# Start-up fills of the score stacks' constant rows and of the value ring's ones columns, spread over the Vector and GpSimd engines, with their semaphores

A Trainium2 kernel in raw Bass, reviewed for correctness before it was run.

## The reference

~~~python
import numpy as np
import jax
import jax.numpy as jnp
def _softmax(x, axis=-1):
    return jax.nn.softmax(x, axis=axis)
def _gelu(x):
    return jax.nn.gelu(x, approximate=True)
def _silu(x):
    return jax.nn.silu(x)
def _sigmoid(x):
    return jax.nn.sigmoid(x)
def _layernorm(x, axis=-1, eps=1e-05):
    m = jnp.mean(x, axis=axis, keepdims=True)
    v = jnp.var(x, axis=axis, keepdims=True)
    return (x - m) / jnp.sqrt(v + eps)
def _scatter_add(tgt, idx, src, axis=0):
    return tgt.at[idx].add(src)
def _segment_sum(src, seg, n):
    return jax.ops.segment_sum(src, seg, n)
kernel_name = 'mk_flamingo_gated_d1_seqx_r4_251a6f'
def setup_inputs(seed: int=0):
    np.random.seed(seed)
    _w = jnp.asarray
    def _rec_inputs():
        import jax
        import jax.numpy as jnp
        _rk = jax.random.key(seed)
        x = -0.0002928 + 1 * jax.random.normal(jax.random.fold_in(_rk, 1), (8, 512, 256), jnp.float32)
        _lenS = 512 - jax.random.randint(jax.random.fold_in(_rk, 7), (8,), 0, max(1, 512 // 4) + 1, jnp.int32)
        _lenS2 = 512 - jax.random.randint(jax.random.fold_in(_rk, 8), (8,), 0, max(1, 512 // 4) + 1, jnp.int32)
        _ctx_1024P = jax.random.normal(jax.random.fold_in(_rk, 11), (8, 16, 256), jnp.float32)
        _ctx_1024c = jax.random.dirichlet(jax.random.fold_in(_rk, 511), 0.3 * jnp.ones((16,), jnp.float32), (8, 512))
        _ctx_1024t = jnp.einsum('bsk,bkd->bsd', _ctx_1024c, _ctx_1024P)
        _ctx_1024t = _ctx_1024t * jax.lax.rsqrt(jnp.mean(jnp.square(_ctx_1024t)) + 1e-12) * 0.953939
        ctx_1024 = -1.39393e-06 + 0.999914 * (_ctx_1024t + 0.3 * jax.random.normal(jax.random.fold_in(_rk, 611), (8, 512, 256), jnp.float32))
        _validS = jnp.arange(512)[None, :] < _lenS[:, None]
        _validS2 = jnp.arange(512)[None, :] < _lenS2[:, None]
        _causal = jnp.tril(jnp.ones((512, 512), dtype=bool))
        mask_Bx1x1x4096_ff0 = jnp.where(jnp.ones((8, 1, 1, 1024), dtype=bool), 0.0, -1000000000.0).astype(jnp.float32)
        _g = jax.random.normal(jax.random.fold_in(_rk, 9001), (2, 1), jnp.float32)
        _g = jnp.sign(_g) * jnp.maximum(jnp.abs(_g), 1.0) + (_g == 0) * 1.0
        g_xattn = _g[0]
        g_ffn = _g[1]
        return (x, ctx_1024, mask_Bx1x1x4096_ff0, g_xattn, g_ffn)
    x, ctx_1024, mask_Bx1x1x4096_ff0, g_xattn, g_ffn = _rec_inputs()
    def _L0_xattn_setup():
        import jax, jax.numpy as jnp
        import numpy as np
        B, SQ, SE, H, NH = (2, 512, 512, 256, 16)
        HD = H // NH
        def _split_heads(x):
            b, s, _ = x.shape
            return x.reshape(b, s, NH, HD).transpose(0, 2, 1, 3)
        key = jax.random.key(seed)
        ks = jax.random.split(key, 8)
        s = 1.0 / np.sqrt(H)
        return {'hidden_states': jax.random.normal(ks[0], (B, SQ, H), jnp.float32), 'encoder_hidden_states': jax.random.normal(ks[1], (B, SE, H), jnp.float32), 'attention_mask': jnp.zeros((B, 1, 1, SQ + SE), jnp.float32), 'Wq': jax.random.normal(ks[2], (H, H), jnp.float32) * s, 'bq': jnp.zeros((H,), jnp.float32), 'Wk': jax.random.normal(ks[3], (H, H), jnp.float32) * s, 'bk': jnp.zeros((H,), jnp.float32), 'Wv': jax.random.normal(ks[4], (H, H), jnp.float32) * s, 'bv': jnp.zeros((H,), jnp.float32)}
    _L0_xattn_all = _L0_xattn_setup()
    _L0_xattn_in = {k: v for k, v in _L0_xattn_all.items() if k in ('Wq', 'bq', 'Wk', 'bk', 'Wv', 'bv')}
    del _L0_xattn_all
    def _L0_ffn_setup():
        import jax, jax.numpy as jnp
        import numpy as np
        E = 8
        K = 2
        D = 256
        F = 1024
        EPS = 1e-05
        def _layernorm(h, g, b):
            mu = h.mean(axis=-1, keepdims=True)
            var = ((h - mu) ** 2).mean(axis=-1, keepdims=True)
            return (h - mu) * jax.lax.rsqrt(var + EPS) * g[:, None, :] + b[:, None, :]
        key = jax.random.key(seed)
        ks = jax.random.split(key, 8)
        B, S = (2, 512)
        x = jax.random.normal(ks[0], (B, S, D), dtype=jnp.float32)
        Wr = jax.random.normal(ks[1], (D, E), dtype=jnp.float32) / np.sqrt(D)
        br = jnp.zeros((E,), dtype=jnp.float32)
        W1 = jax.random.normal(ks[2], (E, D, F), dtype=jnp.float32) / np.sqrt(D)
        b1 = jnp.zeros((E, F), dtype=jnp.float32)
        g1 = jnp.ones((E, F), dtype=jnp.float32)
        be1 = jnp.zeros((E, F), dtype=jnp.float32)
        W2 = jax.random.normal(ks[3], (E, F, D), dtype=jnp.float32) / np.sqrt(F)
        b2 = jnp.zeros((E, D), dtype=jnp.float32)
        g2 = jnp.ones((E, D), dtype=jnp.float32)
        be2 = jnp.zeros((E, D), dtype=jnp.float32)
        return {'x': x, 'Wr': Wr, 'br': br, 'W1': W1, 'b1': b1, 'g1': g1, 'be1': be1, 'W2': W2, 'b2': b2, 'g2': g2, 'be2': be2}
    _L0_ffn_all = _L0_ffn_setup()
    _L0_ffn_in = {k: v for k, v in _L0_ffn_all.items() if k in ('Wr', 'br', 'W1', 'b1', 'g1', 'be1', 'W2', 'b2', 'g2', 'be2')}
    del _L0_ffn_all
    return {'x': x, 'ctx_1024': ctx_1024, 'mask_Bx1x1x4096_ff0': mask_Bx1x1x4096_ff0, 'g_xattn': g_xattn, 'g_ffn': g_ffn, 'L0_xattn_Wq': _L0_xattn_in['Wq'], 'L0_xattn_bq': _L0_xattn_in['bq'], 'L0_xattn_Wk': _L0_xattn_in['Wk'], 'L0_xattn_bk': _L0_xattn_in['bk'], 'L0_xattn_Wv': _L0_xattn_in['Wv'], 'L0_xattn_bv': _L0_xattn_in['bv'], 'L0_ffn_Wr': _L0_ffn_in['Wr'], 'L0_ffn_br': _L0_ffn_in['br'], 'L0_ffn_W1': _L0_ffn_in['W1'], 'L0_ffn_b1': _L0_ffn_in['b1'], 'L0_ffn_g1': _L0_ffn_in['g1'], 'L0_ffn_be1': _L0_ffn_in['be1'], 'L0_ffn_W2': _L0_ffn_in['W2'], 'L0_ffn_b2': _L0_ffn_in['b2'], 'L0_ffn_g2': _L0_ffn_in['g2'], 'L0_ffn_be2': _L0_ffn_in['be2']}
def reference(x, ctx_1024, mask_Bx1x1x4096_ff0, g_xattn, g_ffn, L0_xattn_Wq, L0_xattn_bq, L0_xattn_Wk, L0_xattn_bk, L0_xattn_Wv, L0_xattn_bv, L0_ffn_Wr, L0_ffn_br, L0_ffn_W1, L0_ffn_b1, L0_ffn_g1, L0_ffn_be1, L0_ffn_W2, L0_ffn_b2, L0_ffn_g2, L0_ffn_be2):
    import jax
    import jax.numpy as jnp
    def _L0_xattn_ref(hidden_states, encoder_hidden_states, attention_mask, Wq, bq, Wk, bk, Wv, bv):
        import jax, jax.numpy as jnp
        import numpy as np
        B, SQ, SE, H, NH = (2, 512, 512, 256, 16)
        HD = H // NH
        def _split_heads(x):
            b, s, _ = x.shape
            return x.reshape(b, s, NH, HD).transpose(0, 2, 1, 3)
        all_hs = jnp.concatenate([hidden_states, encoder_hidden_states], axis=1)
        q = _split_heads(hidden_states @ Wq + bq)
        k = _split_heads(all_hs @ Wk + bk)
        v = _split_heads(all_hs @ Wv + bv)
        scores = jnp.einsum('bhqd,bhkd->bhqk', q, k) / jnp.sqrt(jnp.float32(HD))
        scores = scores + attention_mask
        probs = jax.nn.softmax(scores, axis=-1)
        ctx = jnp.einsum('bhqk,bhkd->bhqd', probs, v)
        ctx = ctx.transpose(0, 2, 1, 3).reshape(hidden_states.shape[0], hidden_states.shape[1], H)
        return ctx
    def _L0_ffn_ref(x, Wr, br, W1, b1, g1, be1, W2, b2, g2, be2):
        import jax, jax.numpy as jnp
        import numpy as np
        E = 8
        K = 2
        D = 256
        F = 1024
        EPS = 1e-05
        def _layernorm(h, g, b):
            mu = h.mean(axis=-1, keepdims=True)
            var = ((h - mu) ** 2).mean(axis=-1, keepdims=True)
            return (h - mu) * jax.lax.rsqrt(var + EPS) * g[:, None, :] + b[:, None, :]
        B, S, _ = x.shape
        xt = x.reshape(-1, D)
        logits = xt @ Wr + br
        p = jax.nn.softmax(logits, axis=-1)
        probs, idx = jax.lax.top_k(p, K)
        probs = probs / probs.sum(axis=-1, keepdims=True)
        h = jnp.einsum('td,edf->etf', xt, W1) + b1[:, None, :]
        h = _layernorm(jax.nn.relu(h), g1, be1)
        y = jnp.einsum('etf,efd->etd', h, W2) + b2[:, None, :]
        y = _layernorm(jax.nn.relu(y), g2, be2)
        gate = (jax.nn.one_hot(idx, E, dtype=x.dtype) * probs[..., None]).sum(axis=1)
        out = jnp.einsum('te,etd->td', gate, y)
        return out.reshape(B, S, D)
    x = x + jnp.tanh(g_xattn[0]) * _L0_xattn_ref(_layernorm(x, axis=-1), ctx_1024, mask_Bx1x1x4096_ff0, L0_xattn_Wq, L0_xattn_bq, L0_xattn_Wk, L0_xattn_bk, L0_xattn_Wv, L0_xattn_bv)
    x = x + jnp.tanh(g_ffn[0]) * _L0_ffn_ref(_layernorm(x, axis=-1), L0_ffn_Wr, L0_ffn_br, L0_ffn_W1, L0_ffn_b1, L0_ffn_g1, L0_ffn_be1, L0_ffn_W2, L0_ffn_b2, L0_ffn_g2, L0_ffn_be2)
    return x
_drawn_inputs = setup_inputs
def setup_inputs(seed=0):
    import zlib
    import numpy as np
    out = dict(_drawn_inputs(seed))
    spreads = {'L0_xattn_bq': (0.0, 0.1),
     'L0_xattn_bk': (0.0, 0.1),
     'L0_xattn_bv': (0.0, 0.1),
     'L0_ffn_br': (0.0, 0.1),
     'L0_ffn_b1': (0.0, 0.1),
     'L0_ffn_g1': (1.0, 0.2),
     'L0_ffn_be1': (0.0, 0.1),
     'L0_ffn_b2': (0.0, 0.1),
     'L0_ffn_g2': (1.0, 0.2),
     'L0_ffn_be2': (0.0, 0.1)}
    factors = {}
    for name, (base, spread) in spreads.items():
        noise = np.random.default_rng([zlib.crc32(name.encode()), seed]).standard_normal(out[name].shape)
        drawn = base * np.exp(spread * noise) if base else spread * noise
        out[name] = jnp.asarray(drawn.astype(out[name].dtype))
    for name, factor in factors.items():
        out[name] = (out[name] * factor).astype(out[name].dtype)
    return out
~~~

## The kernel before

This version passed the check below.

Parts that the change does not touch are left out, as marked.

~~~python
from contextlib import ExitStack
import concourse.bass as bass
from concourse import mybir
F32 = mybir.dt.float32
BF16 = mybir.dt.bfloat16
I32 = mybir.dt.int32
U32 = mybir.dt.uint32
ALU = mybir.AluOpType
ACT = mybir.ActivationFunctionType
AX = mybir.AxisListType
P = 128
B, S, D = 8, 512, 256
NH, HD = 16, 16
KEYS = 2 * S
GH = 4
G = NH // GH
KT = KEYS // P
QT = S // P
DC = D // P
UNITS = B * G
EPS = 1e-5
Q_PART = (0, 0, 1, 1, 0, 2)
K_PART = (0, 1, 0, 1, 2, 0)
PARTS = 3
PROD = len(Q_PART) * HD
R_MASK = PROD
R_MAX = R_MASK + PARTS
ROWS = R_MAX + PARTS
LOADS = 2 * len(Q_PART) + 1
E, F = 8, 1024
FC = F // P
HC = FC // 2
TOP = 2
TOKENS = B * S
TT = TOKENS // P
CONSTS = 4
SLOT_TILES = TOP * TOKENS // P + E - 1
LOOP_END = (SLOT_TILES - 4) // 2
def before(n, limit):
    return isinstance(n, int) and n < limit
def beyond(j):
    return isinstance(j, int) and j >= SLOT_TILES
def carve(region, at, shape, dt=F32):
    n = 1
    for d in shape[1:]:
        n *= d
    cols = n * (2 if dt == BF16 else 4) // 4
    v = region[0:shape[0], at:at + cols]
    if dt != F32:
        v = v.bitcast(dt)
    if len(shape) == 2:
        return v
    names = "abcdefgh"[:len(shape) - 1]
    return v.rearrange(f"p ({' '.join(names)}) -> p {' '.join(names)}", **dict(zip(names, shape[1:])))
def flamingo_kernel(nc, x, ctx_in, mask, g_xattn, g_ffn, Wq, bq, Wk, bk, Wv, bv,
                    Wr, br, W1, b1, g1, be1, W2, b2, g2, be2, out):
    with ExitStack() as ctx:
        def sb(name, shape, dt=F32):
            return ctx.enter_context(nc.sbuf_tensor(name, shape, dt))
        def sem(name):
            return ctx.enter_context(nc.semaphore(name))
        def dram(name, shape, dt=F32):
            return nc.dram_tensor(name, shape, dt, kind="Internal").ap()
        q_parts = dram("q_parts", (B, PARTS, D, S), BF16)
        k_parts = dram("k_parts", (B, PARTS, D, KEYS), BF16)
        mask_parts = dram("mask_parts", (PARTS, B, KEYS), BF16)
        acc_d = dram("acc_d", (TOKENS + P, D))
        xn2_d = dram("xn2_d", (TOKENS, D))
        big = sb("big", [P, E * (DC * F + FC * D)])
        mid = sb("mid", [P, E * F])
        small = sb("small", [P, 4864])
        q_stack = carve(big, 0, [P, G, GH, S], BF16)
        k_stack = carve(big, 4096, [P, G, GH, KEYS], BF16)
        probs = carve(big, 12288, [P, 2, GH, S])
        v_ring = carve(big, 16384, [P, G, KT, GH, 32])
        v_all = carve(big, 20480, [P, KT, D])
        all_t = carve(big, 22528, [P, DC, KEYS])
# ... lines 78 to 82 left out
        x_res = carve(small, 0, [P, QT, D])
        o_sb = carve(small, 1024, [P, S])
        ctx_n = carve(small, 1536, [P, QT, GH * HD])
        xn2 = carve(small, 1792, [P, QT, D])
        xn2_t = carve(small, 2816, [P, DC, S])
        wq, wk, wv = (carve(big, 30208 + 512 * i, [P, DC, D]) for i in range(3))
        wr = sb("wr", [P, DC, E]); b_r = sb("b_r", [P, E])
        logits = carve(small, 4352, [P, TT, E])
        gf_raw = sb("gf_raw", [P, 1]); gf_tanh = sb("gf_tanh", [P, 1])
        b_q = sb("b_q", [P, DC]); b_qs = sb("b_qs", [P, DC]); b_k = sb("b_k", [P, DC])
        b_v = carve(small, 4096, [P, D])
        ident = sb("ident", [P, P])
        g_raw = sb("g_raw", [P, 1]); g_tanh = sb("g_tanh", [P, 1])
        stat1 = sb("stat1", [P, QT, 6]); mv1 = sb("mv1", [P, QT, 2]); rstd1 = sb("rstd1", [P, QT])
        minus_half = sb("minus_half", [P, QT]); zero = sb("zero", [P, 1])
        stat2 = sb("stat2", [P, QT, 6]); mv2 = sb("mv2", [P, QT, 2]); rstd2 = sb("rstd2", [P, QT])
        m_half = carve(big, 31744, [P, 2, GH * QT * 2]); m_row = carve(big, 31808, [P, GH * QT])
        m_neg = carve(big, 31824, [GH * QT, P]); m_rest = carve(big, 31952, [GH * QT, P])
        m_parts = carve(big, 32080, [GH * QT, PARTS, P], BF16)
        r_sum = sb("r_sum", [P, QT, GH]);
        mk = carve(big, 32272, [64, P]); mk_rest = carve(big, 32400, [64, P]); mk_parts = carve(big, 32528, [64, PARTS, P], BF16)
        ps_t = ctx.enter_context(nc.psum_tensor("ps_t", [P, GH, S], F32))
        ps_s = ctx.enter_context(nc.psum_tensor("ps_s", [P, 2, S], F32))
        ps_o = ctx.enter_context(nc.psum_tensor("ps_o", [P, S], F32))
        ps_m = ctx.enter_context(nc.psum_tensor("ps_m", [P, S], F32))
        x_loaded = sem("x_loaded"); c_loaded = sem("c_loaded"); w_loaded = sem("w_loaded")
        const_ready = sem("const_ready"); ident_zero = sem("ident_zero"); bq_scaled = sem("bq_scaled"); bv_scaled = sem("bv_scaled"); res_biased = sem("res_biased"); g_ready = sem("g_ready")
        mask_loaded = sem("mask_loaded"); mask_step = sem("mask_step"); mask_stored = sem("mask_stored")
        stats1 = sem("stats1"); agg1 = sem("agg1"); rstd1_step = sem("rstd1_step"); x_normed = sem("x_normed")
        t_ready = sem("t_ready"); t_evac = sem("t_evac")
        qk_ready = sem("qk_ready"); qk_evac = sem("qk_evac"); qk_split = sem("qk_split"); parts_stored = [sem(f"parts_stored{h}") for h in range(2)]
        v_ready = sem("v_ready"); v_evac = sem("v_evac"); v_copied = sem("v_copied")
        stack_loaded = [sem(f"stack_loaded{g}") for g in range(G)]
        s_ready = sem("s_ready"); s_used = sem("s_used"); m_reduced = sem("m_reduced")
        m_ready = sem("m_ready"); m_evac = sem("m_evac"); m_split = sem("m_split")
        max_loaded = [sem(f"max_loaded{g}") for g in range(G)]
        st_ready = sem("st_ready"); exp_done = sem("exp_done"); pv_done = sem("pv_done")
        o_copied = sem("o_copied"); o_ready = sem("o_ready"); o_recip = sem("o_recip"); o_evac = sem("o_evac")
        res_loaded = sem("res_loaded"); x1_added = sem("x1_added")
        stats2 = sem("stats2"); agg2 = sem("agg2"); rstd2_step = sem("rstd2_step"); x1_normed = sem("x1_normed")
        x1_stored = sem("x1_stored"); xn2_stored = sem("xn2_stored")
        l_ready = sem("l_ready"); l_evac = sem("l_evac"); r_ready = sem("r_ready"); r_evac = sem("r_evac")
        ones_ready = sem("ones_ready"); ones_set = sem("ones_set");
        x_v = x.rearrange("b (t p) d -> b p t d", p=P)
        c_v = ctx_in.rearrange("b (t p) d -> b p t d", p=P)
        xn2_v = xn2_d.rearrange("(b t p) d -> b p t d", t=QT, p=P)
        x1_v = acc_d[0:TOKENS, :].rearrange("(b t p) d -> b p t d", t=QT, p=P)
        PLAN = {0: ["T0"], 1: ["M", "T1"], 2: ["O", "T2"], 3: ["T3"], 4: ["Q0"], 5: ["Q1"], 6: ["Q2"],
                7: ["Q3"], 8: ["Q4"], 9: ["M", "Q5"], 10: ["O"], 11: ["V0"], 12: ["V1"], 13: ["V2"], 14: ["V3"],
                17: ["M"], 18: ["O"], 19: ["L0"], 20: ["L1"], 22: ["R"], 25: ["M"], 26: ["O"]}
        def plan(step, first, last):
            for use in PLAN.get(step, []):
                if use[0] in "TQV" and last:
                    continue
                if use == "M" and last and step >= 24:
                    continue
                if first and (use == "O" and step < 8 or use[0] in "LR"):
                    continue
                yield use
        def third_bank(step, first, last):
            return not list(plan(step, first, last)) and not (last and step >= 16)
        w1_sb = carve(big, 0, [P, E, DC, F])
        w2_sb = carve(big, E * DC * F, [P, E, FC, D])
        b1_bc = carve(mid, 0, [P, E, F])
        h_sb = carve(small, 0, [P, 2, F])
        ht_sb = carve(small, 2048, [P, FC, P])
        x_sb = carve(small, 3072, [P, 2, D])
        xt_sb = carve(small, 3584, [P, 2, DC, P])
        y_sb = carve(small, 4096, [P, 3, D])
        late = sb("late", [P, 3 * E * D])
        g2_bc, be2_bc, b2_bc = (carve(late, i * E * D, [P, E, D]) for i in range(3))
        is_lane = carve(late, 0, [P, 2, TOP, QT, P])
        in_tile = carve(late, 2048, [P, 2, TOP, QT, SLOT_TILES])
        slot_of = carve(late, 3200, [P, 2, TOP, QT, 2, SLOT_TILES])
        gb_rows = carve(small, 3840, [E * FC, 2, P])
        g1_t = sb("g1_t", [P, 2, E * FC])
        h_stat = sb("h_stat", [P, 2, 6]); h_mv = sb("h_mv", [P, 2, 2]); h_rstd = sb("h_rstd", [P, 2])
        y_stat = sb("y_stat", [P, 6]); y_mv = sb("y_mv", [P, 2]); y_rstd = sb("y_rstd", [P, 1])
        ra, rb, rc, one1, one2, base_a, base_b = (carve(small, 256 * i, [P, TT, E]) for i in range(7))
        rank = carve(small, 1792, [P, E]); rank_i = carve(small, 1800, [P, E], I32)
        step_f = carve(small, 1808, [P, TT]); step_i = carve(small, 1840, [P, TT], I32)
        slot_f = carve(small, 1872, [P, SLOT_TILES]); slot_i = carve(small, 1952, [P, SLOT_TILES], I32)
        top1, top2, den, best = (carve(small, 2048 + 32 * i, [P, TT]) for i in range(4))
        tiles_e, start_a, start_b, count_e = (carve(small, 2176 + 8 * i, [P, E]) for i in range(4))
        more = carve(small, 2304, [P, E, TT])
# ... lines 168 to 640 left out
        def _(sp):
# ... lines 642 to 652 left out
            def load_stack(b, g):
                for r in range(len(Q_PART)):
                    h0 = g * GH * HD
                    src = q_parts[b, Q_PART[r], h0:h0 + GH * HD, :].rearrange("(h d) t -> d h t", d=HD)
                    sp.dma_start(q_stack[r * HD:(r + 1) * HD, g, :, :], src).then_inc(stack_loaded[g], 16)
                    src = k_parts[b, K_PART[r], h0:h0 + GH * HD, :].rearrange("(h d) t -> d h t", d=HD)
                    sp.dma_start(k_stack[r * HD:(r + 1) * HD, g, :, :], src).then_inc(stack_loaded[g], 16)
                src = mask_parts[:, b, :].unsqueeze(1).to_broadcast((PARTS, GH, KEYS))
                sp.dma_start(k_stack[R_MASK:R_MAX, g, :, :], src).then_inc(stack_loaded[g], 16)
            def load_max(b, g):
                sp.wait_ge(m_split, 4 * (G * b + g + 1))
                for j in range(PARTS):
                    sp.dma_start(q_stack[R_MAX + j:R_MAX + j + 1, g, :, :].rearrange("o h (t q) -> o (h t) q", q=P),
                                 m_parts[:, j, :]).then_inc(max_loaded[g], 16)
            def batch(b, first=False, last=False):
# ... lines 668 to 707 left out
                    sp.wait_ge(max_loaded[3], 16 * PARTS * B)
                    load_w2(7)
                    sp.wait_ge(st_ready, 2 * KT * (G * b + 3))
                    load_w1(4)
                if not last:
                    sp.wait_ge(st_ready, 2 * KT * (G * b + 2))
                    load_stack(b + 1, 1)
                    load_max(b + 1, 0)
                    sp.wait_ge(st_ready, 2 * KT * (G * b + 3))
                    load_stack(b + 1, 2)
            def store_x1(b):
                sp.wait_ge(x1_added, G * (b + 1))
                sp.dma_start(x1_v[b], x_res[:, :, :]).then_inc(x1_stored, 16)
                sp.wait_ge(x1_normed, QT * (b + 1))
                sp.dma_start(xn2_v[b], xn2[:, :, :]).then_inc(xn2_stored, 16)
                sp.wait_ge(x1_stored, 16 * (b + 1))
            def load_next(b):
                if isinstance(b, int) and b >= B:
                    return
                load_x(b)
            sp.dma_start(mk[:, :], mask.rearrange("b o n (k c) -> (b o n k) c", c=P)).then_inc(mask_loaded, 16)
            load_x(0)
            for w, t in ((Wq, wq), (Wk, wk), (Wv, wv)):
                sp.dma_start(t[:, :, :], w.rearrange("(c p) n -> p c n", p=P)).then_inc(w_loaded, 16)
            sp.dma_start(b_q[:, :], bq.rearrange("(c p) -> p c", p=P), allow_slow_non_contiguous=True).then_inc(w_loaded, 16)
            sp.dma_start(b_k[:, :], bk.rearrange("(c p) -> p c", p=P), allow_slow_non_contiguous=True).then_inc(w_loaded, 16)
            sp.dma_start(b_v[:, :], bv.partition_broadcast(P)).then_inc(w_loaded, 16)
            sp.dma_start(g_raw[:, :], g_xattn.partition_broadcast(P)).then_inc(w_loaded, 16)
            sp.dma_start(wr[:, :, :], Wr.rearrange("(c p) e -> p c e", p=P)).then_inc(w_loaded, 16)
            sp.dma_start(b_r[:, :], br.partition_broadcast(P)).then_inc(w_loaded, 16)
            sp.dma_start(gf_raw[:, :], g_ffn.partition_broadcast(P)).then_inc(w_loaded, 16)
            sp.dma_start(gb_rows[:, 0, :], g1.rearrange("e (c p) -> (e c) p", p=P)).then_inc(gb_loaded, 16)
            sp.dma_start(gb_rows[:, 1, :], be1.rearrange("e (c p) -> (e c) p", p=P)).then_inc(gb_loaded, 16)
            sp.wait_ge(mask_step, 4)
            sp.dma_start(mask_parts.rearrange("j b (k c) -> (b k) j c", c=P), mk_parts[:, :, :]).then_inc(mask_stored, 16)
            sp.wait_ge(t_ready, 4)
            load_x(1)
            for i in range(5):
                store_parts(0, i)
            for half in range(2):
                sp.wait_ge(parts_stored[half], 16 * 2)
            sp.wait_ge(mask_stored, 16)
            sp.wait_ge(ones_set, 3)
            load_stack(0, 0)
            store_parts(0, 5)
            for half in range(2):
                sp.wait_ge(parts_stored[half], 16 * 3)
            for g in range(1, G):
                load_stack(0, g)
            load_max(0, 0)
            sp.dma_start(acc_d[TOKENS:TOKENS + P, :], x[0, 0:P, :]).then_inc(spare_stored, 16)
            sp.dma_start(b1_bc[:, :, :], b1.partition_broadcast(P)).then_inc(experts_loaded, 16)
            batch(0, first=True)
            with sp.Fori(1, B - 2) as b:
                batch(b)
            batch(B - 2)
            batch(B - 1, last=True)
            store_x1(B - 1)
            experts_sync(sp)
        @block.tensor
        def _(pe):
            EVAC = {"T": t_evac, "Q": qk_evac, "V": v_evac, "M": m_evac, "O": o_evac, "L": l_evac, "R": r_evac, "S": s_used}
            prev = [None]
            def spare_free():
                if prev[0] is not None:
                    kind, n = prev[0]
                    pe.wait_ge(EVAC[kind], n + 1)
            def use_T(b, i):
                src = x_in if i < 2 else c_in
                if i == 0:
                    pe.wait_ge(x_normed, QT * (b + 1))
                if i == 2:
                    pe.wait_ge(c_loaded, 16 * (b + 1))
                for t in range(QT):
                    mm = pe.transpose(bank("T", b, i)[:, t * P:(t + 1) * P], src[:, t, (i % 2) * P:(i % 2 + 1) * P], ident[:, :])
                mm.then_inc(t_ready, 1)
            def use_Q(b, i):
                pe.wait_ge(t_evac, 4 * b + 4 if i > 1 else 4 * b + 2)
                c, h = (i, 0) if i < 2 else divmod(i - 2, 2)
                w = wq if i < 2 else wk
                if isinstance(b, int) and b == 0 and i >= 4:
                    pe.wait_ge(qk_evac, i - 3)
                for k in range(DC):
                    mm = pe.matmul(bank("Q", b, i), w[:, k, c * P:(c + 1) * P], all_t[:, k, h * S:(h + 1) * S],
                                   start=(k == 0), stop=(k == DC - 1))
# ... lines 793 to 840 left out
            def scores_max(w, g, i, bank=None, back=2):
                h, t, half = i // 8, i // 2 % QT, i % 2
                n = 32 * w + i
                if bank is None and not before(n, 2):
                    pe.wait_ge(s_used, n + 1 - back)
                pe.matmul(ps_s[:, i % 2, :] if bank is None else bank, q_stack[0:R_MAX, g, h, t * P:(t + 1) * P],
                          k_stack[0:R_MAX, g, h, half * S:(half + 1) * S], start=True, stop=True).then_inc(s_ready, 1)
            def scores_t(b, g, k, pair):
                n = KT * (G * b + g) + k
# ... lines 850 to 853 left out
                for h in (2 * pair, 2 * pair + 1):
                    mm = pe.matmul(ps_t[:, h, :], k_stack[0:ROWS, g, h, k * P:(k + 1) * P], q_stack[0:ROWS, g, h, :],
                                   start=True, stop=True)
                mm.then_inc(st_ready, 1)
            def probs_v(b, g, k):
# ... lines 859 to 864 left out
                for h in range(GH):
                    mm = pe.matmul(ps_o[32 * h:32 * h + 32, :], v_ring[:, g, k, h, :], probs[:, k % 2, h, :],
                                   start=(k == 0), stop=(k == KT - 1))
                mm.then_inc(pv_done, 1)
# ... lines 869 to 877 left out
                        w = G * b + g + 2
                        if i == 3 and third_bank(step, first, last):
                            spare_free()
                            scores_max(w, slot, 4 * k + i, bank=ps_m[:, :])
                            prev[0] = ("S", 32 * w + 4 * k + i)
                        else:
                            skip = i == 1 and not (first and step == 0) and third_bank((step - 1) % 32, first, last)
                            scores_max(w, slot, 4 * k + i, back=4 if skip else 2)
                    ahead(0)
                    scores_t(b, g, k, 0)
                    ahead(1)
                    uses = list(plan(step, first, last))
                    scores_t(b, g, k, 1)
                    for use in uses[0:1]:
                        spare(use, b, G * b + g)
                    ahead(2)
                    ahead(3)
                    if step:
                        probs_v(b, (step - 1) // KT, (step - 1) % KT)
                    elif not first:
                        probs_v(b - 1, G - 1, KT - 1)
                    for use in uses[1:]:
                        spare(use, b, G * b + g)
            pe.wait_ge(const_ready, CONSTS)
            pe.wait_ge(w_loaded, 16 * 10)
            for i in range(4):
                use_T(0, i)
            for i in range(6):
                use_Q(0, i)
            for i in range(4):
                use_V(0, i)
            pe.wait_ge(v_evac, 4)
            pe.wait_ge(gb_loaded, 32)
            for i in range(2):
                mm = pe.transpose(ps_o[:, i * 64:(i + 1) * 64], gb_rows[:, i, :], ident[0:64, 0:64])
            mm.then_inc(gb_ready, 1)
            for w in range(2):
                pe.wait_ge(stack_loaded[w], 16 * LOADS)
                for i in range(32):
                    scores_max(w, w, i)
                if w == 0:
                    spare("M", 0, -1)
            batch(0, first=True)
            with pe.Fori(1, B - 2) as b:
                prev[0] = ("S", 32 * (G * b + 1) + 31)
                batch(b)
            prev[0] = ("S", 32 * (G * (B - 2) + 1) + 31)
            batch(B - 2)
            batch(B - 1, last=True)
            probs_v(B - 1, G - 1, KT - 1)
            for use in ("O", "L0", "L1", "R"):
                spare(use, B, UNITS)
            experts_tensor(pe)
        @block.scalar
        def _(act):
            def evac_T(b, i):
                act.wait_ge(t_ready, 4 * b + i + 1)
                o = S * (i // 2)
                act.activation(all_t[:, i % 2, o:o + S], bank("T", b, i), ACT.Copy).then_inc(t_evac, 1)
            def evac_Q(b, i):
                act.wait_ge(qk_ready, 6 * b + i + 1)
                if not (isinstance(b, int) and b == 0 and i < 2):
                    act.wait_ge(qk_split, 4 * (6 * b + i - 1))
                bias = b_qs[:, i:i + 1] if i < 2 else b_k[:, (i - 2) // 2:(i - 2) // 2 + 1]
                act.activation(proj[:, i % 2, :], bank("Q", b, i), ACT.Identity, bias=bias,
                               scale=HD ** -0.5 if i < 2 else 1.0).then_inc(qk_evac, 1)
            def evac_V(b, i):
                act.wait_ge(v_ready, 4 * b + i + 1)
                if i == 0 and not before(b, 1):
                    act.wait_ge(v_copied, G * b)
                act.activation(v_all[:, 2 * i:2 * i + 2, :], bank("V", b, i).rearrange("p (n d) -> p n d", d=D),
                               ACT.Copy, scale=g_tanh[:, 0:1]).then_inc(v_evac, 1)
            def evac_L(b, i):
                act.wait_ge(l_ready, 2 * b + i + 1)
                if i == 0 and not before(b, 1):
                    act.wait_ge(r_ready, b)
                act.activation(xn2_t[:, i, :], ps_m[:, :], ACT.Copy).then_inc(l_evac, 1)
            def copy_O(u):
                act.wait_ge(pv_done, KT * (u + 1))
                if not before(u, 1):
                    act.wait_ge(o_ready, u)
                act.activation(o_sb[:, :], ps_o[:, :], ACT.Copy).then_inc(o_copied, 1)
            def exp(b, g, k, pair):
                n = KT * (G * b + g) + k
                act.wait_ge(st_ready, 2 * n + pair + 1)
# ... lines 963 to 982 left out
            act.wait_ge(w_loaded, 16 * 10)
            act.activation(b_qs[:, :], b_q[:, :], ACT.Copy, scale=HD ** -0.5).then_inc(bq_scaled, 1)
            act.activation(g_tanh[:, :], g_raw[:, :], ACT.Tanh).then_inc(g_ready, 1)
            act.activation(gf_tanh[:, :], gf_raw[:, :], ACT.Tanh).then_inc(g_ready, 1)
# ... lines 987 to 1004 left out
        def _(dve):
# ... lines 1006 to 1060 left out
            def evac_O(u):
                dve.wait_ge(o_ready, u + 1)
                o = ps_m[:, :].rearrange("p (t h d) -> p t h d", t=QT, h=GH)
                dve.reciprocal(r_sum[:, :, :], o[:, :, :, HD]).then_inc(o_recip, 1)
                dve.wait_ge(o_recip, u + 1)
                if not before(u, 1):
                    dve.wait_ge(x1_added, u)
                dve.tensor_tensor(ctx_n[:, :, :].rearrange("p t (h d) -> p t h d", d=HD), o[:, :, :, 0:HD],
                                  r_sum[:, :, :].unsqueeze(3).to_broadcast((P, QT, GH, HD)),
                                  ALU.mult).then_inc(o_evac, 1)
            def ahead(u, g, k, i, first, last):
                if not (last and g >= 2):
                    third = i == 2 and third_bank(g * KT + k, first, last)
                    reduce_max(u + 2, g % 2, 4 * k + i)
                    reduce_max(u + 2, g % 2, 4 * k + i + 1, bank=ps_m[:, :] if third else None)
            HALF = (range(0, QT // 2), range(QT // 2, QT))
            def batch(b, first=False, last=False, stats=True):
                for step in range(G * KT):
                    g, k = divmod(step, KT)
                    u = G * b + g
                    if k == 0 and not (last and g == 3):
                        join_max(u + 1, (g + 1) % 2)
                    ahead(u, g, k, 0, first, last)
                    for use in plan(step, first, last):
                        if use == "M":
                            evac_M(u + 1)
                        if use == "O":
                            evac_O(u - 1)
                        if use == "R":
                            evac_R(b - 1)
                    ahead(u, g, k, 2, first, last)
                    if not first:
                        if step in (5, 6):
                            stats_x1(b - 1, HALF[step - 5])
                        if step == 7:
                            means_x1(b - 1)
                        if step in (11, 12):
                            norm_x1(b - 1, HALF[step - 11])
                    if stats and not last:
                        if step in (11, 12):
                            stats_x(b + 2, HALF[step - 11])
                        if step == 13:
                            means_x(b + 2)
                        if step in (19, 20):
                            norm_x(b + 2, HALF[step - 19])
            stats_x(0)
            means_x(0)
            norm_x(0)
            two_ones = 1 + 0x3F80 / 2.0 ** 23
            for stack in (q_stack, k_stack):
                dve.memset(stack[R_MASK:P, :, :, :].bitcast(F32), two_ones).then_inc(ones_set, 1)
            dve.memset(v_ring[:, :, :, :, HD:32], 1.0).then_inc(ones_set, 1)
            dve.wait_ge(w_loaded, 16 * 10)
            dve.wait_ge(g_ready, 2)
            dve.tensor_scalar(b_v[:, :], b_v[:, :], g_tanh[:, 0:1], None, ALU.mult).then_inc(bv_scaled, 1)
            for i in range(6):
                dve.wait_ge(qk_evac, i + 1)
                if i >= 2:
                    dve.wait_ge(parts_stored[i % 2], 16 * (i // 2))
                split3(nc.vector, [proj_parts[:, i % 2, j, :] for j in range(PARTS)], proj[:, i % 2, :], rest[:, i % 2, :],
                       qk_split, 4 * i)
            dve.wait_ge(gb_ready, 1)
            dve.tensor_copy(g1_t[:, :, :], ps_o[:, 0:P].rearrange("p (i n) -> p i n", i=2)).then_inc(gb_evac, 1)
            stats_x(1)
            means_x(1)
            norm_x(1)
            for w in range(2):
                for i in range(32):
                    reduce_max(w, w, i)
                if w == 0:
                    join_max(0, 0)
                    evac_M(0)
            batch(0, first=True)
            with dve.Fori(1, B - 2) as b:
                batch(b)
            batch(B - 2, stats=False)
            batch(B - 1, last=True)
            evac_O(UNITS - 1)
            stats_x1(B - 1)
            means_x1(B - 1)
            norm_x1(B - 1)
            evac_R(B - 1)
            experts_vector(dve)
        @block.gpsimd
        def _(pool):
            def rstd_x(b):
                hold(pool, agg1, QT * (b + 1))
                pool.tensor_scalar(rstd1[:, :], mv1[:, :, 1], EPS, None, ALU.add).then_inc(rstd1_step, 1)
                hold(pool, rstd1_step, 2 * b + 1)
                pool.tensor_tensor(rstd1[:, :], rstd1[:, :], minus_half[:, :], ALU.pow).then_inc(rstd1_step, 1)
            def split_Q(b, i):
                n = 6 * b + i
                hold(pool, qk_evac, n + 1)
                if not before(n, 2):
                    hold(pool, parts_stored[i % 2], 16 * (3 * b + i // 2))
                split3(pool, [proj_parts[:, i % 2, j, :] for j in range(PARTS)], proj[:, i % 2, :], rest[:, i % 2, :],
                       qk_split, 4 * n)
            def split_M(u, last_slot, loads):
                hold(pool, m_evac, u + 1)
                if not before(u, 1):
                    hold(pool, max_loaded[last_slot], 16 * PARTS * loads)
                split3(pool, [m_parts[:, j, :] for j in range(PARTS)], m_neg[:, :], m_rest[:, :], m_split, 4 * u)
            def copy_V(b, g):
                hold(pool, v_evac, 4 * (b + 1))
                if not before(b, 1):
                    hold(pool, pv_done, KT * (G * (b - 1) + g + 1))
                v = v_all[:, :, g * GH * HD:(g + 1) * GH * HD].rearrange("p k (h d) -> p k h d", d=HD)
                pool.tensor_tensor(v_ring[:, g, :, :, 0:HD], v,
                                   zero[:, 0:1].unsqueeze(2).unsqueeze(3).to_broadcast((P, KT, GH, HD)), ALU.add).then_inc(v_copied, 1)
            def add_x(b, g):
                if g == 0:
# ... lines 1172 to 1175 left out
                pool.wait_ge(o_evac, G * b + g + 1)
                o = g * GH * HD
                pool.tensor_tensor(x_res[:, :, o:o + GH * HD], x_res[:, :, o:o + GH * HD], ctx_n[:, :, :],
                                   ALU.add).then_inc(x1_added, 1)
            def rstd_x1(b):
# ... lines 1181 to 1184 left out
            def batch(b, first=False, last=False, norm=True):
                for step in range(G * KT):
                    g, k = divmod(step, KT)
                    u = G * b + g
                    if step == 4 and not first:
                        copy_V(b, 3)
                    if step == 20 and not last:
                        copy_V(b + 1, 0)
                        copy_V(b + 1, 1)
                    if step == 28 and not last:
                        copy_V(b + 1, 2)
                    for use in plan(step, first, last):
                        if use == "M":
                            split_M(u + 1, g, b + 1)
                        if use == "O":
                            if g == 0:
                                add_x(b - 1, 3)
                            else:
                                add_x(b, g - 1)
                        if use[0] == "Q":
                            split_Q(b + 1, int(use[1]))
                    if step == 7 and not first:
                        rstd_x1(b - 1)
                    if step == 15 and norm and not last:
                        rstd_x(b + 2)
            pool.memset(ones[:, :], 1.0).then_inc(ones_ready, 1)
            pool.wait_ge(ones_ready, 1)
            pool.affine_select(out=tri[:, :], in_=ones[:, :], compare_op=ALU.is_gt, fill=0.0, base=0,
                               pattern=[[1, P]], channel_multiplier=-1).then_inc(const_ready, 1)
            pool.memset(minus_half[:, :], -0.5).then_inc(const_ready, 1)
            pool.memset(zero[:, :], 0.0).then_inc(const_ready, 1)
            pool.memset(ident[:, :], 0.0).then_inc(ident_zero, 1)
            hold(pool, ident_zero, 1)
            pool.affine_select(out=ident[:, :], in_=ident[:, :], compare_op=ALU.not_equal, fill=1.0, base=0,
                               pattern=[[-1, P]], channel_multiplier=1).then_inc(const_ready, 1)
            pool.wait_ge(const_ready, CONSTS)
            hold(pool, mask_loaded, 16)
            pool.tensor_copy(mk_parts[:, 0, :], mk[:, :]).then_inc(mask_step, 1)
            hold(pool, mask_step, 1)
            pool.tensor_tensor(mk_rest[:, :], mk[:, :], mk_parts[:, 0, :], ALU.subtract).then_inc(mask_step, 1)
            hold(pool, mask_step, 2)
            pool.tensor_copy(mk_parts[:, 1, :], mk_rest[:, :]).then_inc(mask_step, 1)
            pool.wait_ge(mask_step, 3)
            pool.tensor_tensor(mk_parts[:, 2, :], mk_rest[:, :], mk_parts[:, 1, :], ALU.subtract).then_inc(mask_step, 1)
            rstd_x(0)
            rstd_x(1)
            pool.wait_ge(bv_scaled, 1)
            for g in range(4):
                copy_V(0, g)
            split_M(0, None, None)
            batch(0, first=True)
            with pool.Fori(1, B - 2) as b:
                batch(b)
            batch(B - 2, norm=False)
            batch(B - 1, last=True)
            add_x(B - 1, 3)
            rstd_x1(B - 1)
            experts_gpsimd(pool)
_INS = ['x', 'ctx_1024', 'mask_Bx1x1x4096_ff0', 'g_xattn', 'g_ffn', 'L0_xattn_Wq', 'L0_xattn_bq', 'L0_xattn_Wk',
        'L0_xattn_bk', 'L0_xattn_Wv', 'L0_xattn_bv', 'L0_ffn_Wr', 'L0_ffn_br', 'L0_ffn_W1', 'L0_ffn_b1', 'L0_ffn_g1',
        'L0_ffn_be1', 'L0_ffn_W2', 'L0_ffn_b2', 'L0_ffn_g2', 'L0_ffn_be2']
_OUTS = [((8, 512, 256), 'float32')]
def kernel(**inputs):
    import numpy as _np
    import concourse.bacc as _bacc
    from concourse import mybir as _mybir
    from concourse.bass_utils import run_bass_kernel_spmd as _run
    nc = _bacc.Bacc("TRN2", target_bir_lowering=False, num_devices=1)
    arrays, args = {}, []
    for name in _INS:
        a = _np.ascontiguousarray(inputs[name])
        arrays[f"in_{name}_dram"] = a
        args.append(nc.dram_tensor(f"in_{name}_dram", a.shape, _mybir.dt.from_np(a.dtype), kind="ExternalInput").ap())
    for i, (shape, dtype) in enumerate(_OUTS):
        dt = _mybir.dt.from_np(_np.dtype(dtype))
        args.append(nc.dram_tensor(f"out_{i}_dram", shape, dt, kind="ExternalOutput").ap())
    flamingo_kernel(nc, *args)
    r = _run(nc, [arrays], core_ids=[0])
    return r.results[0]["out_0_dram"]
~~~

## The change

The change shortens the prologue of the attention part. The constant rows of `q_stack` are filled as the Vector engine's first work, while it would wait for `x`, and those of `k_stack` are filled by GpSimd between its two reciprocal-deviation steps. The ones columns of `v_ring` are not needed for the stack loads, so that fill moves behind the Vector engine's projection splits and gets its own semaphore, `v_ones_set`. TensorE waits for that semaphore before the first batch, and the sync queue now waits for only two fills before it loads the stacks.

~~~diff
--- before.py
+++ after.py
@@ -25,8 +25,9 @@
 PROD = len(Q_PART) * HD
 R_MASK = PROD
 R_MAX = R_MASK + PARTS
 ROWS = R_MAX + PARTS
+TWO_ONES = 1 + 0x3F80 / 2.0 ** 23
 LOADS = 2 * len(Q_PART) + 1
 E, F = 8, 1024
 FC = F // P
 HC = FC // 2
@@ -121,9 +122,9 @@
         res_loaded = sem("res_loaded"); x1_added = sem("x1_added")
         stats2 = sem("stats2"); agg2 = sem("agg2"); rstd2_step = sem("rstd2_step"); x1_normed = sem("x1_normed")
         x1_stored = sem("x1_stored"); xn2_stored = sem("xn2_stored")
         l_ready = sem("l_ready"); l_evac = sem("l_evac"); r_ready = sem("r_ready"); r_evac = sem("r_evac")
-        ones_ready = sem("ones_ready"); ones_set = sem("ones_set");
+        ones_ready = sem("ones_ready"); ones_set = sem("ones_set"); v_ones_set = sem("v_ones_set");
         x_v = x.rearrange("b (t p) d -> b p t d", p=P)
         c_v = ctx_in.rearrange("b (t p) d -> b p t d", p=P)
         xn2_v = xn2_d.rearrange("(b t p) d -> b p t d", t=QT, p=P)
         x1_v = acc_d[0:TOKENS, :].rearrange("(b t p) d -> b p t d", t=QT, p=P)
@@ -746,9 +747,9 @@
                 store_parts(0, i)
             for half in range(2):
                 sp.wait_ge(parts_stored[half], 16 * 2)
             sp.wait_ge(mask_stored, 16)
-            sp.wait_ge(ones_set, 3)
+            sp.wait_ge(ones_set, 2)
             load_stack(0, 0)
             store_parts(0, 5)
             for half in range(2):
                 sp.wait_ge(parts_stored[half], 16 * 3)
@@ -916,8 +917,9 @@
                 for i in range(32):
                     scores_max(w, w, i)
                 if w == 0:
                     spare("M", 0, -1)
+            pe.wait_ge(v_ones_set, 1)
             batch(0, first=True)
             with pe.Fori(1, B - 2) as b:
                 prev[0] = ("S", 32 * (G * b + 1) + 31)
                 batch(b)
@@ -1102,15 +1104,12 @@
                         if step == 13:
                             means_x(b + 2)
                         if step in (19, 20):
                             norm_x(b + 2, HALF[step - 19])
+            dve.memset(q_stack[R_MASK:P, :, :, :].bitcast(F32), TWO_ONES).then_inc(ones_set, 1)
             stats_x(0)
             means_x(0)
             norm_x(0)
-            two_ones = 1 + 0x3F80 / 2.0 ** 23
-            for stack in (q_stack, k_stack):
-                dve.memset(stack[R_MASK:P, :, :, :].bitcast(F32), two_ones).then_inc(ones_set, 1)
-            dve.memset(v_ring[:, :, :, :, HD:32], 1.0).then_inc(ones_set, 1)
             dve.wait_ge(w_loaded, 16 * 10)
             dve.wait_ge(g_ready, 2)
             dve.tensor_scalar(b_v[:, :], b_v[:, :], g_tanh[:, 0:1], None, ALU.mult).then_inc(bv_scaled, 1)
             for i in range(6):
@@ -1118,8 +1117,9 @@
                 if i >= 2:
                     dve.wait_ge(parts_stored[i % 2], 16 * (i // 2))
                 split3(nc.vector, [proj_parts[:, i % 2, j, :] for j in range(PARTS)], proj[:, i % 2, :], rest[:, i % 2, :],
                        qk_split, 4 * i)
+            dve.memset(v_ring[:, :, :, :, HD:32], 1.0).then_inc(v_ones_set, 1)
             dve.wait_ge(gb_ready, 1)
             dve.tensor_copy(g1_t[:, :, :], ps_o[:, 0:P].rearrange("p (i n) -> p i n", i=2)).then_inc(gb_evac, 1)
             stats_x(1)
             means_x(1)
@@ -1226,8 +1226,9 @@
             pool.tensor_copy(mk_parts[:, 1, :], mk_rest[:, :]).then_inc(mask_step, 1)
             pool.wait_ge(mask_step, 3)
             pool.tensor_tensor(mk_parts[:, 2, :], mk_rest[:, :], mk_parts[:, 1, :], ALU.subtract).then_inc(mask_step, 1)
             rstd_x(0)
+            pool.memset(k_stack[R_MASK:P, :, :, :].bitcast(F32), TWO_ONES).then_inc(ones_set, 1)
             rstd_x(1)
             pool.wait_ge(bv_scaled, 1)
             for g in range(4):
                 copy_V(0, g)
~~~

## The check

The check is the build for the chip, then a run in the instruction-level simulator with its race detector on. The run must end, and the outputs must be finite and agree with the reference within bounds. The ways it can end:

A. it passes
B. a data race: two accesses to the same memory (SBUF, PSUM or DRAM) that nothing orders, a PSUM bank conflict among them
C. a semaphore race: a wait that different increments can meet, or an increment or clear that is not ordered with a wait and can change what the wait sees
D. deadlock or hang: instructions wait on each other for ever, whether the build finds the cycle, the simulator stops, or the run times out
E. NaN or inf turns up in an output or on the way
F. wrong values: finite, but they differ from the reference by more than the check allows
G. a read of memory that was never written or still holds another tile's data, or an access out of bounds
H. the build refuses the kernel: no space, an operand or instruction that the hardware rules do not allow, or a check of the builder such as low-precision accumulation
I. the chip stops the program with an error

## The review, before the run

**`q_stack` and `k_stack` constant rows.** The writers are now `dve.memset(q_stack[R_MASK:P...])` and `pool.memset(k_stack[R_MASK:P...])`. Rows 96 to 127 are covered in both.
- - Apart from the expert weight loads, the DMAs that overwrite parts of them are the mask parts in `k_stack` rows 96..98 and `load_max` in `q_stack` rows 99..101. All come after `sp.wait_ge(ones_set, 2)` in the sync queue.
- TensorE first reads the stacks after `pe.wait_ge(stack_loaded[w], 16 * LOADS)`. Those DMAs were issued after the `ones_set` wait, so both fills are ordered before the matmuls.

**`ones_set` count.** Vector gives one increment and GpSimd gives one. Nothing else shown touches the semaphore. The only wait asks for the full total of 2, so neither engine alone can satisfy it, and the order of the increments does not matter. No wait on the old value 3 remains in the code shown.

**`v_ring`.** This is the place that deserves the least trust. Before, the ones fill preceded `bv_scaled` in Vector order, and GpSimd waits for `bv_scaled` before `copy_V`. Now the fill comes after `bv_scaled`, so that edge is gone.
- The two writes use disjoint columns: `HD:32` for the fill and `0:HD` for `copy_V`.
- An ordering also remains. `rstd_x(1)` on GpSimd holds on `agg1` at `QT * 2`. The second `QT` increments come from the Vector statistics for batch 1 (`stats_x(1)`, `means_x(1)`), which follow the fill in program order. `copy_V(0, g)` comes after `rstd_x(1)`. This is the same kind of edge as the old one.
- The reader is `probs_v`, first issued inside `batch(0)`. `pe.wait_ge(v_ones_set, 1)` stands right before that batch. It replaces the old path through `ones_set` and the stack loads. Later batches rewrite only columns `0:HD`, so one increment is enough for every loop trip.

**Deadlock.**
- The `q_stack` fill waits for nothing.
- - After the constants and the mask parts, the `k_stack` fill waits only for `rstd_x(0)`, which needs `agg1` at 4 from the Vector engine's first statistics and thus only `load_x(0)`. It sits before `rstd_x(1)`. So it does not depend on `load_x(1)`, which is issued only after `t_ready` reaches 4.
- The `v_ring` fill follows the six splits. Splits 4 and 5 need `parts_stored` at 32. The sync queue reaches that by storing parts 0 to 3 before its `ones_set` wait, so there is no cycle.
- TensorE's `v_ones_set` wait comes after the first two score windows. The fill precedes the `reduce_max` work those windows need, so the wait adds no new dependency.

**Memory overlap of the earlier fill.** `q_stack` takes columns 0..4095 of `big` and `k_stack` takes 4096..12287. The visible prologue buffers `v_all`, `all_t`, the weights and the `m_*` and `mk_*` areas start at 20480 or later. The five hidden lines presumably place `x_in`, `c_in`, `proj`, `rest` and `proj_parts`. By the shapes their uses suggest, these fill exactly 24576..30207.

**Legality and value.** GpSimd writes SBUF, not PSUM, with an fp32 view starting at partition 96. `TWO_ONES` has the bit pattern 0x3F803F80, which is two bf16 ones and exact in fp32. The access pattern is the one the Vector engine used before.

**Uninitialised reads.** Every constant row is still filled, and `v_ring` columns 16..31 are still filled in full. One extra semaphore, on about sixty visible ones, looks safe against the 256 the Trainium skill's overview page gives per NeuronCore, of which some are reserved.

**Numerics.** Values and arithmetic are unchanged.

The remaining doubt is how the detector treats two engines raising one semaphore without order, and the interleaved columns of `v_ring`. The full-total wait and the `agg1` edge answer these.

Chances: A 92%, B 3%, C 2%, D 1%, E 0.3%, F 0.4%, G 0.5%, H 0.5%, I 0.3%.

Forecast: A

## The result

The version failed with a data race.

~~~text
RaceCondition: Serialization hazard (Pool instruction with Q7 core 6 writing SBUF partitions 96-111 then Pool instruction with Q7 core 0 writing SBUF partitions 96-111): the earlier instruction is Pool instruction #17 and engine Pool is only synchronized with Pool instructions through #16 when the current instruction issues; two Q7 cores both reading, or both writing, the same 16 SBUF partitions at the same time can corrupt data and hang the Pool engine (seen on trn2 hardware). Make the Pool engine wait for the earlier instruction's completion before it issues the current one.
Earlier instruction:
I-9784 :  PL TensorTensor wait:S[rstd1_step]>=1 out=[dt.float32@rstd1_set:[[4, 128], [1, 4]]] in=[dt.float32@rstd1_set:[[4, 128], [1, 4]], dt.float32@minus_half_set:[[4, 128], [1, 4]]] op=AluOpType.pow  update:S[rstd1_step]++1
Current instruction:
I-9785 :  PL Memset out=[dt.float32@big_set+3149824:[[32768, 32], [1, 8192]]] mode=Const constant=1065369472  update:S[ones_set]++1
~~~

## The repair

A later version passed the same check. Against the failing version:

~~~diff
--- before.py
+++ after.py
@@ -117,19 +117,19 @@
         s_ready = sem("s_ready"); s_used = sem("s_used"); m_reduced = sem("m_reduced")
         m_ready = sem("m_ready"); m_evac = sem("m_evac"); m_split = sem("m_split")
         max_loaded = [sem(f"max_loaded{g}") for g in range(G)]
         st_ready = sem("st_ready"); exp_done = sem("exp_done"); pv_done = sem("pv_done")
         o_copied = sem("o_copied"); o_ready = sem("o_ready"); o_recip = sem("o_recip"); o_evac = sem("o_evac")
         res_loaded = sem("res_loaded"); x1_added = sem("x1_added")
         stats2 = sem("stats2"); agg2 = sem("agg2"); rstd2_step = sem("rstd2_step"); x1_normed = sem("x1_normed")
         x1_stored = sem("x1_stored"); xn2_stored = sem("xn2_stored")
         l_ready = sem("l_ready"); l_evac = sem("l_evac"); r_ready = sem("r_ready"); r_evac = sem("r_evac")
-        ones_ready = sem("ones_ready"); ones_set = sem("ones_set"); v_ones_set = sem("v_ones_set");
+        ones_ready = sem("ones_ready"); q_ones_set = sem("q_ones_set"); k_ones_set = sem("k_ones_set"); v_ones_set = sem("v_ones_set");
         x_v = x.rearrange("b (t p) d -> b p t d", p=P)
         c_v = ctx_in.rearrange("b (t p) d -> b p t d", p=P)
         xn2_v = xn2_d.rearrange("(b t p) d -> b p t d", t=QT, p=P)
         x1_v = acc_d[0:TOKENS, :].rearrange("(b t p) d -> b p t d", t=QT, p=P)
         PLAN = {0: ["T0"], 1: ["M", "T1"], 2: ["O", "T2"], 3: ["T3"], 4: ["Q0"], 5: ["Q1"], 6: ["Q2"],
                 7: ["Q3"], 8: ["Q4"], 9: ["M", "Q5"], 10: ["O"], 11: ["V0"], 12: ["V1"], 13: ["V2"], 14: ["V3"],
                 17: ["M"], 18: ["O"], 19: ["L0"], 20: ["L1"], 22: ["R"], 25: ["M"], 26: ["O"]}
         def plan(step, first, last):
             for use in PLAN.get(step, []):
@@ -742,19 +742,20 @@
             sp.wait_ge(mask_step, 4)
             sp.dma_start(mask_parts.rearrange("j b (k c) -> (b k) j c", c=P), mk_parts[:, :, :]).then_inc(mask_stored, 16)
             sp.wait_ge(t_ready, 4)
             load_x(1)
             for i in range(5):
                 store_parts(0, i)
             for half in range(2):
                 sp.wait_ge(parts_stored[half], 16 * 2)
             sp.wait_ge(mask_stored, 16)
-            sp.wait_ge(ones_set, 2)
+            sp.wait_ge(q_ones_set, 1)
+            sp.wait_ge(k_ones_set, 1)
             load_stack(0, 0)
             store_parts(0, 5)
             for half in range(2):
                 sp.wait_ge(parts_stored[half], 16 * 3)
             for g in range(1, G):
                 load_stack(0, g)
             load_max(0, 0)
             sp.dma_start(acc_d[TOKENS:TOKENS + P, :], x[0, 0:P, :]).then_inc(spare_stored, 16)
             sp.dma_start(b1_bc[:, :, :], b1.partition_broadcast(P)).then_inc(experts_loaded, 16)
@@ -1099,19 +1100,19 @@
                         if step in (11, 12):
                             norm_x1(b - 1, HALF[step - 11])
                     if stats and not last:
                         if step in (11, 12):
                             stats_x(b + 2, HALF[step - 11])
                         if step == 13:
                             means_x(b + 2)
                         if step in (19, 20):
                             norm_x(b + 2, HALF[step - 19])
-            dve.memset(q_stack[R_MASK:P, :, :, :].bitcast(F32), TWO_ONES).then_inc(ones_set, 1)
+            dve.memset(q_stack[R_MASK:P, :, :, :].bitcast(F32), TWO_ONES).then_inc(q_ones_set, 1)
             stats_x(0)
             means_x(0)
             norm_x(0)
             dve.wait_ge(w_loaded, 16 * 10)
             dve.wait_ge(g_ready, 2)
             dve.tensor_scalar(b_v[:, :], b_v[:, :], g_tanh[:, 0:1], None, ALU.mult).then_inc(bv_scaled, 1)
             for i in range(6):
                 dve.wait_ge(qk_evac, i + 1)
                 if i >= 2:
@@ -1221,19 +1222,21 @@
             hold(pool, mask_loaded, 16)
             pool.tensor_copy(mk_parts[:, 0, :], mk[:, :]).then_inc(mask_step, 1)
             hold(pool, mask_step, 1)
             pool.tensor_tensor(mk_rest[:, :], mk[:, :], mk_parts[:, 0, :], ALU.subtract).then_inc(mask_step, 1)
             hold(pool, mask_step, 2)
             pool.tensor_copy(mk_parts[:, 1, :], mk_rest[:, :]).then_inc(mask_step, 1)
             pool.wait_ge(mask_step, 3)
             pool.tensor_tensor(mk_parts[:, 2, :], mk_rest[:, :], mk_parts[:, 1, :], ALU.subtract).then_inc(mask_step, 1)
             rstd_x(0)
-            pool.memset(k_stack[R_MASK:P, :, :, :].bitcast(F32), TWO_ONES).then_inc(ones_set, 1)
+            pool.wait_ge(rstd1_step, 2)
+            pool.memset(k_stack[R_MASK:P, :, :, :].bitcast(F32), TWO_ONES).then_inc(k_ones_set, 1)
+            pool.wait_ge(k_ones_set, 1)
             rstd_x(1)
             pool.wait_ge(bv_scaled, 1)
             for g in range(4):
                 copy_V(0, g)
             split_M(0, None, None)
             batch(0, first=True)
             with pool.Fori(1, B - 2) as b:
                 batch(b)
             batch(B - 2, norm=False)
~~~

## Why

The fault is one line in the GpSimd prologue: `pool.memset(k_stack[R_MASK:P, :, :, :].bitcast(F32), TWO_ONES).then_inc(ones_set, 1)`, placed straight after `rstd_x(0)` with no wait between the two.

**The two instructions.** `rstd_x(0)` ends with the `ALU.pow` on `rstd1[:, :]`, over all 128 partitions. The tool prints it as the earlier instruction, with output `[[4, 128], [1, 4]]`. The current instruction is the memset at `big_set+3149824`, pattern `[[32768, 32], [1, 8192]]`. Since 96 * 32768 + 4096 = 3149824, this is `k_stack` at column 4096 of `big`, from partition `R_MASK` = 96, over 32 partitions.

**The conflict.** The two share no bytes, since one writes `rstd1` and the other writes `big`. They share partitions. In the message, Q7 core 6 writes partitions 96-111 for the pow, and Q7 core 0 writes the same partitions for the memset. So the cores appear to be counted from the instruction's start partition. The pow starts at 0, which puts 96-111 on core 6; the memset starts at 96, which puts 96-111 on core 0. That reading is inferred from the message.

**Why nothing orders them.** The pow's own wait is `rstd1_step` >= 1, which the add of `rstd_x(0)` satisfies. Its own increment, to 2, is waited for by no Pool instruction before the memset issues. Hence "only synchronized with Pool instructions through #16" while the pow is #17. Core 0 may finish its share of the pow and begin on partitions 96-111 while core 6 is still writing there.

The earlier version had this fill on the Vector engine. The Pool instructions visible in its prologue, up to `rstd_x(1)`, all start at partition 0 (for example `mk_parts` with 64 rows, `rstd1` with 128), so in each of them a given partition belongs to the same core.

**The repair.**
- `pool.wait_ge(rstd1_step, 2)` removes the reported pair. Only `rstd_x` is seen to raise this semaphore, by two per call, so 2 means that the first pow has completed. This is a true ordering, the one the message asks for.
- `pool.wait_ge(k_ones_set, 1)` closes the mirror case. `rstd_x(1)` next writes `rstd1` over 128 partitions from 0, so core 6 would write 96-111 while core 0 may still be in the memset. The hold of `rstd_x(1)` on `agg1` follows Vector work that does not depend on this memset. No run of a version with only the first wait is shown, so no message names this second pair.
- Splitting `ones_set` into `q_ones_set` and `k_ones_set` serves that second wait. On the shared semaphore, a wait for 1 could be met by the Vector fill, and a wait for 2 would also count the Vector fill's increment. The split does nothing for the reported pair.
- The two waits in the sync queue give the same ordering as the former total of 2.

The repaired version keeps the early `q_stack` fill, the later `v_ring` fill and `pe.wait_ge(v_ones_set, 1)`, and it passes. Those lines have nothing to do with the failure.

The evidence does not settle whether `ones_set` with a total of 2 would have passed by itself, because the run stopped at the first race.

## On a chip

Possibly. The tool message says two Q7 cores writing the same 16 partitions at once can corrupt data and hang the Pool engine, "seen on trn2 hardware", and the GPSIMD page of the Trainium skill confirms that a core goes on to the next Pool instruction without waiting for the others. Whether core 0 would really overtake core 6 in this kernel, where the pow has only four elements per partition, is shown by nothing above.

## The review in hindsight

The review forecast a pass and gave a data race 3%. What the review says of the move to GpSimd, under legality, is true but stops too early: "GpSimd writes SBUF, not PSUM, with an fp32 view starting at partition 96 … The access pattern is the one the Vector engine used before." It does not ask what else differs when the engine changes. The memset is ordered against other engines and queues. Of its neighbours on GpSimd the review says that the fill "waits only for `rstd_x(0)`", but program order alone, and no wait, stands between the pow and the fill.

The code gave the warning. `rstd_x` ends with `.then_inc(rstd1_step, 1)` on a 128-partition instruction, and no wait for that second increment stands before the memset. `R_MASK` is 96, so the memset covers 32 partitions from 96, while its neighbours `rstd1[:, :]` cover 128 from 0. The skill's GPSIMD page says that consecutive Pool instructions are not a barrier between cores. That core 0 takes partitions 96-111 of such an instruction is stated only by the message, and the page's fixed mapping of cores to partitions does not predict it. Still, the change of partition range between two unwaited Pool instructions was reason to ask for a wait.

The place named for least trust, `v_ring`, was sound: its lines are unchanged in the version that passes. The finding of no deadlock also fits that version.

## What to carry to other kernels

When an instruction moves to GpSimd, check it against the Pool instructions before and after it, even when they share no bytes. If one starts at a different partition, the same 16 partitions can fall to different Q7 cores, and program order does not keep those cores apart. Wait for the earlier instruction's completion increment on both sides of the odd one. If another engine raises the same semaphore, wait for the full total, or give the moved instruction its own so that the wait means only that instruction.
